# A change to a kernel

A Trainium2 kernel in raw Bass. Each change is traced through the code before it is run; then its result is given, and at the end why.

## The inputs

From the reference program:

~~~python
kernel_name = 'mk_seq_postln_d1_jaxref_r4_dfec09'
_drawn_inputs = setup_inputs
def setup_inputs(seed: int=0):
    np.random.seed(seed)
    _w = jnp.asarray
    def _L0_attn_setup():
        import jax, jax.numpy as jnp
        import numpy as np
        B, T, C = (4, 512, 256)
        NUM_HEADS = 16
        OUT_DIM = 256
        HEAD_DIM = OUT_DIM // NUM_HEADS
        key = jax.random.key(seed)
        kx, kk, kq, kv, kp = jax.random.split(key, 5)
        return {'x': jax.random.normal(kx, (B, T, C), dtype=jnp.float32), 'W_key': jax.random.normal(kk, (OUT_DIM, C), dtype=jnp.float32), 'W_query': jax.random.normal(kq, (OUT_DIM, C), dtype=jnp.float32), 'W_value': jax.random.normal(kv, (OUT_DIM, C), dtype=jnp.float32), 'W_proj': jax.random.normal(kp, (OUT_DIM, OUT_DIM), dtype=jnp.float32)}
    _L0_attn_in = _L0_attn_setup()
    def _L0_ffn_setup():
        import jax, jax.numpy as jnp
        import numpy as np
        DIM = 256
        NUM_EXPERTS = 8
        HIDDEN = 1024
        CAP_FACTOR = 2.0
        B, S = (4, 512)
        key = jax.random.key(seed)
        ks = jax.random.split(key, 6)
        scale_r = 1.0 / np.sqrt(DIM)
        scale_1 = 1.0 / np.sqrt(DIM)
        scale_2 = 1.0 / np.sqrt(HIDDEN)
        return {'x': jax.random.normal(ks[0], (B, S, DIM), dtype=jnp.float32), 'router_w': jax.random.uniform(ks[1], (NUM_EXPERTS, DIM), jnp.float32, -scale_r, scale_r), 'w1': jax.random.uniform(ks[2], (NUM_EXPERTS, DIM, HIDDEN), jnp.float32, -scale_1, scale_1), 'b1': jax.random.uniform(ks[3], (NUM_EXPERTS, HIDDEN), jnp.float32, -scale_1, scale_1), 'w2': jax.random.uniform(ks[4], (NUM_EXPERTS, HIDDEN, DIM), jnp.float32, -scale_2, scale_2), 'b2': jax.random.uniform(ks[5], (NUM_EXPERTS, DIM), jnp.float32, -scale_2, scale_2)}
    _L0_ffn_in = _L0_ffn_setup()
    _d = {'L0_attn_x': _L0_attn_in['x'], 'L0_attn_W_key': _L0_attn_in['W_key'], 'L0_attn_W_query': _L0_attn_in['W_query'], 'L0_attn_W_value': _L0_attn_in['W_value'], 'L0_attn_W_proj': _L0_attn_in['W_proj'], 'L0_ffn_router_w': _L0_ffn_in['router_w'], 'L0_ffn_w1': _L0_ffn_in['w1'], 'L0_ffn_b1': _L0_ffn_in['b1'], 'L0_ffn_w2': _L0_ffn_in['w2'], 'L0_ffn_b2': _L0_ffn_in['b2']}
    _x0 = _d['L0_attn_x']
    _d['L0_attn_x'] = jax.random.normal(jax.random.fold_in(jax.random.key(seed), 1), (8, 512, 256), dtype=_x0.dtype)
    del _x0
    return _d
def setup_inputs(seed=0):
    import zlib
    import numpy as np
    out = dict(_drawn_inputs(seed))
    spreads = {}
    factors = {'L0_ffn_b1': 8.0, 'L0_ffn_b2': 8.0}
    for name, (base, spread) in spreads.items():
        noise = np.random.default_rng([zlib.crc32(name.encode()), seed]).standard_normal(out[name].shape)
        drawn = base * np.exp(spread * noise) if base else spread * noise
        out[name] = jnp.asarray(drawn.astype(out[name].dtype))
    for name, factor in factors.items():
        out[name] = (out[name] * factor).astype(out[name].dtype)
    return out
~~~

## The kernel

This version passes the check below. Parts that the changes do not touch are left out, as marked.

~~~python
import numpy as np
import concourse.bass as bass
from concourse import mybir
from contextlib import ExitStack
F32 = mybir.dt.float32
F32R = mybir.dt.float32r
BF16 = mybir.dt.bfloat16
I32 = mybir.dt.int32
U32 = mybir.dt.uint32
ALU = mybir.AluOpType
ACT = mybir.ActivationFunctionType
AX = mybir.AxisListType
P = 128
B, T, C = 8, 512, 256
H, D = 16, 16
E, HID = 8, 1024
CAP = int(T * 2.0 / E) + 1
KC = C // P
TT = T // P
KH = HID // P
PAIRS = H // 2
GROUPS = H // 4
# ... lines 23 to 33 left out
ST_UNITS = (((0, 0, 0),), ((0, 1, 0), (0, 3, 384)), ((0, 2, 0), (1, 2, 256)), ((1, 0, 0),), ((1, 1, 0), (1, 3, 384)))
UP = len(ST_UNITS)
ST_AT = {(h, kb): (u, c) for u, unit in enumerate(ST_UNITS) for h, kb, c in unit}
# ... lines 37 to 41 left out
ST_RING, N_RING, PT_RING = 3, 2, 4
STAGES = (
    (0, 0, "res", 0, 0), (0, 0, "stack", 1, 1), (0, 2, "qk", 2, 0), (0, 6, "qk", 2, 1), (0, 8, "onorm", -1, 2),
    (1, 1, "onorm", -1, 3), (1, 3, "ot", -1, 0), (1, 4, "ot", -1, 1), (1, 6, "qk", 2, 2), (1, 8, "proj", -1, 0),
    (1, 9, "proj", -1, 1),
    (2, 0, "stack", 2, 0), (2, 1, "onorm", 0, 0), (2, 2, "qk", 2, 3), (2, 4, "v", 2, 0), (2, 6, "x1", -1, 0),
    (2, 7, "v", 2, 1), (2, 9, "x1t", -1, 0),
# ... lines 49 to 57 stand in the diff
            nat_b, nat_0 = (i + 2, 0) if g == 3 else (i + 1, (g + 1) * N_QUARTER)
            for k in range(10):
                if 0 <= i < B:
                    yield "st", i, (2 * g) * UP + k
                if 0 <= nat_b < B:
                    for n in range(N_QUARTER * k // 10, N_QUARTER * (k + 1) // 10):
                        yield "nat", nat_b, nat_0 + n
                group = i * GROUPS + g - 1
                if k in AV_PLACES and 0 <= group < B * GROUPS:
                    yield "av", group, AV_PLACES.index(k)
# ... lines 68 to 76 stand in the diff
        return ctx.enter_context(nc.psum_tensor(name, shape, dt))
    def sem(name):
        return ctx.enter_context(nc.semaphore(name))
# ... lines 80 to 82 left out
    rw = sb("rw", [P, KC, E], F32)
# ... lines 84 to 110 left out
    lg = sb("lg", [P, TT, E], F32)
    lge = sb("lge", [P, TT, E], F32)
# ... lines 113 to 115 left out
    st_ps = [pb(f"st_ps{n}", [P, T]) for n in range(ST_RING)]
    n_ps = [pb(f"n_ps{n}", [P, T]) for n in range(N_RING)]
    av_ps = pb("av_ps", [P, T])
# ... lines 119 to 124 stand in the diff
    consts = sem("consts")
    dve_step = sem("dve_step")
    xt_in = sem("xt_in")
# ... lines 128 to 145 left out
    dve_ready = sem("dve_ready")
    dve_free = sem("dve_free")
    var_ready = sem("var_ready")
    rstd_ready = sem("rstd_ready")
    x1_ready = sem("x1_ready")
# ... lines 151 to 156 stand in the diff
    @block.sync
    def _(sp):
        def load_xt(b):
            sp.dma_start(xt[:, :, :], xt_d[:, b * T:(b + 1) * T].rearrange("(k p) n -> p k n", p=P)).then_inc(xt_in, 16)
        load_xt(0)
        sp.dma_start(pt[:, 0, 0:3, :], wqkv_d.rearrange("(k p) n -> p k n", p=P)).then_inc(w_in, 16)
        sp.dma_start(wp[:, :, :], wp_d.rearrange("(k p) n -> p k n", p=P)).then_inc(w_in, 16)
        sp.dma_start(rw[:, :, :], rw_d.rearrange("(k p) n -> p k n", p=P)).then_inc(w_in, 16)
        for stage, b, n in steps():
            if stage == "split" and b + 1 < B:
                sp.wait_ge(x_split, b + 1)
                load_xt(b + 1)
            elif stage == "res":
                if b >= 2:
                    sp.wait_ge(x1_out, 32 * (b - 1))
                    sp.wait_ge(act_ready, act_no[("x1t", b - 2, 1)] + 1)
                sp.dma_start(res[:, b % 2, :, :], x_d[b * T:(b + 1) * T, :].rearrange("(t p) n -> p t n", p=P)).then_inc(res_in[b % 2], 16)
            elif stage == "qk":
                tile, which, half_ = 4 * b + n, n % 2, n // 2
                sp.wait_ge(qk_first, tile + 1)
                sp.wait_ge(qk_rest, tile + 1)
                if b >= 2:
                    sp.wait_ge(stack_in[half_][b % 2], 16 * (len(K_RUNS) + len(Q_RUNS)) * (b // 2))
                for part in range(3):
                    dst = part_d[which, b % 2, part, :, 8 * half_:8 * half_ + 8, :]
                    sp.dma_start(dst.rearrange("d h n -> h d n"), parts[:, tile % 2, part, :]).then_inc(parts_out[tile % 2], 16)
            elif stage == "stack":
                for parity in range(2):
                    sp.wait_ge(parts_out[parity], 48 * (2 * b + n + 1))
                if b >= 2:
                    sp.wait_ge(st_done, ((b - 2) * PAIRS + 4 * (n + 1)) * UP)
                for which, stack, runs in ((0, qst, Q_RUNS), (1, kst, K_RUNS)):
                    for at, count, first, step in runs:
                        src = part_d[which, b % 2, first:first + 1 + step * (count - 1):max(step, 1), :, 8 * n:8 * n + 8, :]
                        if step == 0:
                            src = src.to_broadcast([count, D, 8, T])
                        sp.dma_start(stack[at * D:(at + count) * D, b % 2, 8 * n:8 * n + 8, :],
                                     src.rearrange("i d h n -> i d (h n)")).then_inc(stack_in[n][b % 2], 16)
            elif stage == "nm":
# ... lines 196 to 206 stand in the diff
        def link(ins):
            made[0] += 1
            ins.then_inc(pool_step, 1)
            pool.wait_ge(pool_step, made[0])
        link(nc.gpsimd.memset(ident[:, :], 0.0))
        link(nc.gpsimd.affine_select(out=ident[:, :], in_=ident[:, :], compare_op=ALU.not_equal, fill=1.0, base=0,
                                     pattern=[[-1, P]], channel_multiplier=1))
        nc.gpsimd.tensor_copy(ident_b[:, :], ident[:, :]).then_inc(consts, 1)
        link(nc.gpsimd.memset(tri[:, :, :], 0.0))
        nc.gpsimd.affine_select(out=tri[:, :, :], in_=tri[:, :, :], compare_op=ALU.is_ge, fill=BIG_NEG, base=0,
                                pattern=[[0, 4], [-1, P]], channel_multiplier=1).then_inc(consts, 1)
        link(nc.gpsimd.memset(half[:, :], -0.5))
        two_ones = float(np.array([0x3F803F80], np.uint32).view(np.float32)[0])
        nc.gpsimd.memset(kst[KQ:KM, :, :, :].rearrange("p a h n -> p (a h n)").bitcast(F32), two_ones).then_inc(consts, 1)
# ... lines 221 to 226 stand in the diff
                pair, u = n // UP, n % UP
                tiles = [c // P for _, _, c in ST_UNITS[u]]
                x = pt[:, (b * PAIRS + pair) % PT_RING, u, :].rearrange("p (j q) -> p j q", q=P)
                x = x[:, tiles[0]:tiles[-1] + 1:max(1, tiles[-1] - tiles[0]), :]
                nc.gpsimd.affine_select(out=x, in_=x, compare_op=ALU.is_ge, fill=0.0, base=0,
                                        pattern=[[0, len(tiles)], [1, P]], channel_multiplier=-1).then_inc(masked, 1)
            elif stage == "qk":
# ... lines 234 to 240 left out
                link(nc.gpsimd.tensor_tensor(qk_r[:, :], qk_f[:, tile % 2, :], parts[:, tile % 2, 0, :], ALU.subtract))
                link(nc.gpsimd.tensor_tensor(parts[:, tile % 2, 1, :], qk_f[:, tile % 2, :], parts[:, tile % 2, 0, :], ALU.subtract))
                nc.gpsimd.tensor_tensor(parts[:, tile % 2, 2, :], qk_r[:, :], parts[:, tile % 2, 1, :], ALU.subtract).then_inc(qk_rest, 1)
            elif stage == "split":
                pool.wait_ge(x_hi, b + 1)
                nc.gpsimd.tensor_tensor(xt_lo[:, :, :], xt[:, :, :], xt_hi[:, :, :].bitcast(F32), ALU.subtract).then_inc(x_split, 1)
            elif stage == "x1":
# ... lines 248 to 250 left out
    def _(act):
        for stage, b, n in steps():
# ... lines 253 to 261 left out
            elif stage == "split":
# ... lines 263 to 266 left out
                nc.scalar.activation(xt_hi[:, :, :], xt[:, :, :], ACT.Copy).then_inc(x_hi, 1)
            elif stage == "av" and n == 3:
                act.wait_ge(av_done, b + 1)
                if b >= 2:
                    last = ("onorm", (b - 2) // GROUPS, (b - 2) % GROUPS)
                    act.wait_ge(dve_ready, dve_no[last] + 1)
                nc.scalar.activation(av_sb[:, b % 2, :], av_ps[:, :], ACT.Copy).then_inc(av_out, 1)
            elif stage == "qk":
# ... lines 275 to 278 left out
                nc.scalar.activation(parts[:, tile % 2, 0, :], act_ps[:, :], ACT.Copy).then_inc(qk_first, 1)
                nc.scalar.activation(qk_f[:, tile % 2, :], act_ps[:, :], ACT.Copy).then_inc(act_free, 1)
            elif stage == "v":
# ... lines 282 to 285 left out
                src = act_ps[:, :].rearrange("p (t h d) -> p t h d", t=2, h=H)
# ... lines 287 to 289 left out
            elif stage == "nm":
                if b >= 1:
                    act.wait_ge(rows_in, 48 * b)
                nc.scalar.activation(nmt[:, :], nm_ps[0:3 * H, 0:T], ACT.Copy).then_inc(act_free, 1)
            elif stage == "ot":
                if b >= 1:
                    act.wait_ge(dve_ready, dve_no[("proj", b - 1, 1)] + 1)
                nc.scalar.activation(o_t[:, n, :], act_ps[:, :], ACT.Copy).then_inc(act_free, 1)
            elif stage == "x1t":
                if b >= 1:
                    act.wait_ge(dve_ready, dve_no[("logit", b - 1, 0)] + 1)
                nc.scalar.activation(x1t[:, n, :], act_ps[:, :], ACT.Copy).then_inc(act_free, 1)
            elif stage == "logit":
                act.wait_ge(dve_free, dve_no[(stage, b, n)] + 1)
                if b >= 1:
                    act.wait_ge(scored, b)
                nc.scalar.activation(lge[:, :, :], lg[:, :, :], ACT.Exp).then_inc(lexp, 1)
    @block.vector
    def _(dve):
        made = [0]
        def link(ins):
            made[0] += 1
            ins.then_inc(dve_step, 1)
            dve.wait_ge(dve_step, made[0])
        dve.wait_ge(w_in, 48)
        raw = pt[:, 0, 0:3, :].rearrange("p a n -> p (a n)").rearrange("p (k n) -> p k n", k=KC)
        link(nc.vector.tensor_copy(w_hi[:, :, :], raw))
        nc.vector.tensor_tensor(w_lo[:, :, :], raw, w_hi[:, :, :].bitcast(F32), ALU.subtract).then_inc(w_split, 1)
        for stage, b, n in steps():
            if stage in BY_DVE:
                dve.wait_ge(dve_ready, dve_no[(stage, b, n)] + 1)
            if stage == "nat":
# ... lines 322 to 324 left out
                src = n_ps[at % N_RING][:, 0:heads * (qb + 1) * P].rearrange("p (h k) -> p h k", h=heads)
                nc.vector.tensor_reduce(out=nmax[:, b % 2, qb, h0:h0 + heads], in_=src, axis=AX.X, op=ALU.max, negate=True).then_inc(max_done, 1)
            elif stage == "nmcut":
# ... lines 328 to 333 left out
                nc.vector.tensor_tensor(nm3[:, :, 2, :], nmax_r[:, :, :], nm3[:, :, 1, :], ALU.subtract).then_inc(nm_parts, 1)
            elif stage == "onorm":
                src = dve_ps[:, :].rearrange("p (t j v) -> p t j v", t=TT, j=4)
# ... lines 337 to 340 left out
                nc.vector.tensor_tensor(dst, src[:, :, :, 0:D], rden[:, :, :].unsqueeze(3).to_broadcast([P, TT, 4, D]), ALU.mult).then_inc(dve_free, 1)
            elif stage == "proj":
                if n == 0:
                    dve.wait_ge(res_in[b % 2], 16 * (b // 2 + 1))
                rows = res[:, b % 2, 2 * n:2 * n + 2, :].rearrange("p t c -> p (t c)")
                nc.vector.scalar_tensor_tensor(out=rows, in0=dve_ps[:, :], scalar=O_SCALE, in1=rows,
                                               op0=ALU.mult, op1=ALU.add).then_inc(dve_free, 1)
                dve.wait_ge(dve_free, dve_no[(stage, b, n)] + 1)
                for t in (2 * n, 2 * n + 1):
                    ins = nc.vector.bn_stats(stats[:, t, :], res[:, b % 2, t, :])
                    if t % 2 == 0:
                        ins.then_inc(dve_step, 1)
                        made[0] += 1
                link(ins)
                for t in (2 * n, 2 * n + 1):
                    ins = nc.vector.bn_aggr(mv[:, t, :], stats[:, t, :])
                    if t % 2 == 0:
                        ins.then_inc(dve_step, 1)
                        made[0] += 1
                link(ins)
                if n == 1:
                    nc.vector.tensor_scalar_add(ve[:, :], mv[:, :, 1], EPS).then_inc(var_ready, 1)
            elif stage == "x1":
                dve.wait_ge(rstd_ready, b + 1)
                for t in range(TT):
                    row = res[:, b % 2, t, :]
                    nc.vector.tensor_scalar(row, row, mv[:, t, 0:1], rstd[:, t:t + 1], ALU.subtract, ALU.mult).then_inc(x1_ready, 1)
            elif stage == "logit":
                src = dve_ps[:, 0:TT * E].rearrange("p (t e) -> p t e", t=TT)
                link(nc.vector.tensor_reduce(out=lmax[:, :], in_=src, axis=AX.X, op=ALU.max))
# ... lines 371 to 376 stand in the diff
                link(nc.vector.reciprocal(linv[:, :], lsum[:, :]))
                nc.vector.tensor_tensor(scores[:, :, b, :], lge[:, :, :], linv[:, :].unsqueeze(2).to_broadcast([P, TT, E]), ALU.mult).then_inc(scored, 1)
    @block.tensor
    def _(pe):
# ... lines 381 to 383 left out
        for stage, b, n in steps():
            if stage in BY_ACT and act_no[(stage, b, n)]:
                pe.wait_ge(act_free, act_no[(stage, b, n)])
            if stage in BY_DVE and dve_no[(stage, b, n)]:
                pe.wait_ge(dve_free, dve_no[(stage, b, n)])
# ... lines 389 to 400 left out
            elif stage == "nat":
# ... lines 402 to 434 left out
            elif stage == "onorm":
# ... lines 436 to 439 left out
                ins.then_inc(dve_ready, 1)
            elif stage == "qk":
                which, half_ = n % 2, n // 2
                pe.wait_ge(x_split, b + 1)
                cols = slice(which * C + half_ * P, which * C + half_ * P + P)
# ... lines 445 to 448 left out
            elif stage == "v":
                for t in range(2):
                    toks = slice((2 * n + t) * P, (2 * n + t + 1) * P)
                    for at, (w, x) in enumerate(((w_hi, xt_hi), (w_hi, xt_lo), (w_lo, xt_hi))):
# ... lines 453 to 456 left out
            elif stage == "nm":
# ... lines 458 to 461 left out
            elif stage == "ot":
                pe.wait_ge(dve_free, dve_no[("onorm", b, 3)] + 1)
                for t in range(TT):
                    ins = nc.tensor.transpose(act_ps[:, t * P:(t + 1) * P], o_nat[:, t, n * P:(n + 1) * P], ident[:, :])
                ins.then_inc(act_ready, 1)
            elif stage == "proj":
                pe.wait_ge(act_free, act_no[("ot", b, 1)] + 1)
                for t in range(2):
                    toks = slice((2 * n + t) * P, (2 * n + t + 1) * P)
                    for k in range(KC):
                        ins = nc.tensor.matmul(dve_ps[:, t * C:(t + 1) * C], o_t[:, k, toks], wp[:, k, :], start=k == 0, stop=k == KC - 1)
                ins.then_inc(dve_ready, 1)
            elif stage == "x1t":
                pe.wait_ge(x1_ready, TT * (b + 1))
# ... lines 476 to 481 stand in the diff
                    for k in range(KC):
                        ins = nc.tensor.matmul(dve_ps[:, t * E:(t + 1) * E], x1t[:, k, t * P:(t + 1) * P], rw[:, k, :],
# ... lines 484 to 532 stand in the diff
    w2_raw = sb("w2_raw", [P, KH, C], F32)
    w1_hi = sb("w1_hi", [P, 2, KC, HID], F32R)
    w1_lo = sb("w1_lo", [P, 2, KC, HID], F32R)
    w2_hi = sb("w2_hi", [P, 2, KH, C], F32R)
    w2_lo = sb("w2_lo", [P, 2, KH, C], F32R)
    tok = sb("tok", [P, TOK_RING, 3, C], F32)
    tt_hi = sb("tt_hi", [P, TOK_RING, KC, 3 * P], F32R)
    tt_lo = sb("tt_lo", [P, TOK_RING, KC, 3 * P], F32R)
    g = sb("g", [P, G_RING, 3 * P], F32)
    h_hi = sb("h_hi", [P, 2, KH, 3 * P], F32R)
    h_lo = sb("h_lo", [P, 2, KH, 3 * P], F32R)
    y = sb("y", [P, B + 1, C], F32)
# ... lines 545 to 547 left out
    ve2 = sb("ve2", [P, 2, TT], F32)
    half2 = sb("half2", [P, TT], F32)
    rstd2 = sb("rstd2", [P, 2, TT], F32)
# ... lines 551 to 564 stand in the diff
    tp_hi = sem("tp_hi")
    tp_lo = sem("tp_lo")
    h_done = sem("h_done")
    g_done = sem("g_done")
    g_hi, g_lo = sem("g_hi"), sem("g_lo")
    y_done = sem("y_done")
    y_out = sem("y_out")
    y_ready = sem("y_ready")
    added = [sem(f"added{n}") for n in range(B + 1)]
    fin_in = [sem(f"fin_in{n}") for n in range(2)]
    fin_step = sem("fin_step")
    fin_var, fin_rstd, fin_done = sem("fin_var"), sem("fin_rstd"), sem("fin_done")
    fin_out = [sem(f"fin_out{n}") for n in range(2)]
    block = ctx.enter_context(nc.Block())
# ... lines 579 to 605 stand in the diff
        for b in range(B):
            sp.wait_ge(added[b], 16 * E)
            sp.wait_ge(added[LEFT], 16 * E)
            if b >= 2:
                sp.wait_ge(fin_out[b % 2], 16 * (b // 2))
            sp.dma_start(fin[:, b % 2, :, :], acc_d[b * T:(b + 1) * T, :].rearrange("(t p) n -> p t n", p=P)).then_inc(fin_in[b % 2], 16)
            if b:
                store(b - 1)
        store(B - 1)
        for n in range(2):
# ... lines 616 to 646 stand in the diff
        for b in range(B):
            pool.wait_ge(fin_var, b + 1)
# ... lines 649 to 715 stand in the diff
                    dve.wait_ge(y_done, 3 * (q - 1))
                hi = h_hi[:, q % 2, n, 0:cols]
                nc.vector.tensor_copy(hi, g[:, at % G_RING, 0:cols]).then_inc(g_hi, 1)
# ... lines 719 to 742 stand in the diff
            for t in range(TT):
                nc.vector.bn_stats(stats2[:, t, :], fin[:, b % 2, t, :]).then_inc(fin_step, 1)
            dve.wait_ge(fin_step, 2 * TT * b + TT)
# ... lines 746 to 750 left out
            for t in range(TT):
                row = fin[:, b % 2, t, :]
                nc.vector.tensor_scalar(row, row, mv2[:, b % 2, t, 0:1], rstd2[:, b % 2, t:t + 1], ALU.subtract, ALU.mult).then_inc(fin_done, 1)
# ... lines 754 to 767 stand in the diff
                    if q:
                        pe.wait_ge(tp_lo, KC * (q - 1) + k + 1)
                    for at, j in enumerate(tiles):
                        rows = rows_of(j)
# ... lines 772 to 783 stand in the diff
                terms = [(w, x, k) for w, x in ((w1_hi, tt_hi), (w1_hi, tt_lo), (w1_lo, tt_hi)) for k in range(KC)]
                for i, (w, x, k) in enumerate(terms):
                    ins = nc.tensor.matmul(h_ps[at % H_RING][:, 0:cols], w[:, e % 2, k, units], x[:, q % TOK_RING, k, 0:cols],
                                           start=i == 0, stop=i == len(terms) - 1)
                ins.then_inc(h_done, 1)
            elif stage == "down":
                at, rows = 3 * q + n, rows_of(tiles[n])
# ... lines 791 to 797 stand in the diff
                terms = [(x, w, m) for m in range(KH) for x, w in ((h_hi, w2_hi), (h_lo, w2_hi), (h_hi, w2_lo))]
                for i, (x, w, m) in enumerate(terms):
                    ins = nc.tensor.matmul(y_ps[at % Y_RING][0:rows, 0:C], x[:, q % 2, m, toks], w[:, e % 2, m, :],
                                           start=i == 0, stop=i == len(terms) - 1)
                ins.then_inc(y_done, 1)
def build(nc, xt_d, x_d, wqkv_d, wp_d, rw_d, w1_d, b1_d, w2_d, b2_d, out_d):
# ... lines 804 to 815 stand in the diff
    from concourse.bass_utils import run_bass_kernel_spmd
    x = np.asarray(L0_attn_x).reshape(B * T, C)
    wqkv = np.concatenate([np.asarray(L0_attn_W_query).T, np.asarray(L0_attn_W_key).T, np.asarray(L0_attn_W_value).T], axis=1)
    arrays = {
# ... lines 820 to 825 left out
        "in_b1": np.asarray(L0_ffn_b1).reshape(E, KH, P).transpose(2, 0, 1).reshape(P, E * KH),
# ... lines 827 to 829 left out
    arrays = {n: np.ascontiguousarray(a) for n, a in arrays.items()}
    nc = bacc.Bacc("TRN2", target_bir_lowering=False, num_devices=1)
    args = [nc.dram_tensor(n, a.shape, mybir.dt.from_np(a.dtype), kind="ExternalInput").ap() for n, a in arrays.items()]
    out = nc.dram_tensor("out_0", (B * T, C), F32, kind="ExternalOutput").ap()
    build(nc, *args, out)
    r = run_bass_kernel_spmd(nc, [arrays], core_ids=[0])
    return r.results[0]["out_0"].reshape(B, T, C)
~~~

## The check

Each version is built for the chip and then run in the instruction-level simulator with its race detector on. The run must end, and the outputs must be finite and agree with the reference within bounds. A version can fail by a data race, a semaphore race, a deadlock, NaN or inf, wrong values, a read of memory that it has not written, or a refusal by the build. The simulator fills memory that was never written with NaN and refuses most reads of bytes that still belong to an earlier tile.

## Change 1, to the kernel above

~~~diff
--- before.py
+++ after.py
@@ -49,9 +49,11 @@
     (3, 0, "nmcut", 1, 0), (3, 1, "onorm", 0, 1), (3, 2, "nm", 1, 0), (3, 3, "x1t", -1, 1), (3, 5, "logit", -1, 0), (3, 7, "split", 3, 0),
     (3, 9, "score", -1, 0),
 )
+EARLY = 6
+ROUNDS = -(-CAP // 8)
 AV_PLACES = (4, 5, 6, 7)
 BY_ACT = ("qk", "v", "nm", "ot", "x1t")
-BY_DVE = ("onorm", "proj", "logit")
+BY_DVE = ("onorm", "proj", "logit", "pick", "picked")
 def steps():
     for i in range(-3, B + 1):
         for g in range(4):
@@ -68,9 +70,22 @@
                 for gg, kk, stage, ahead, n in STAGES:
                     if (gg, kk) == (g, k) and 0 <= i + ahead < B:
                         yield stage, i + ahead, n
+                place = 10 * g + k
+                if i == B - 1 and place == 1:
+                    yield "pick", 0, 0
+                if i == B - 1 and place >= 3 and place % 2 and (place - 3) // 2 < ROUNDS:
+                    yield "round", 0, (place - 3) // 2
+                if i == B - 1 and place == 2 * ROUNDS + 3:
+                    yield "picked", 0, 0
 def numbers(stages):
     return {x: n for n, x in enumerate(x for x in steps() if x[0] in stages)}
-def attention(nc, ctx, xt_d, x_d, wqkv_d, wp_d, rw_d, x1_d, acc_d, ident, scores):
+def pick_round(nc, link, pool, best, at, r):
+    src, eight = pool[r % 2], slice(8 * r, 8 * r + 8)
+    link(nc.vector.max(best[:, eight], src[:, :]))
+    link(nc.vector.max_index(at[:, eight], best[:, eight], src[:, :]))
+    if r + 1 < ROUNDS:
+        link(nc.vector.match_replace(pool[(r + 1) % 2][:, :], best[:, eight], src[:, :], -1.0))
+def attention(nc, ctx, xt_d, x_d, wqkv_d, wp_d, rw_d, x1_d, acc_d, ident, scores, chosen):
     def sb(name, shape, dt):
         return ctx.enter_context(nc.sbuf_tensor(name, shape, dt))
     def pb(name, shape, dt=F32):
@@ -119,6 +134,12 @@
     act_ps = pb("act_ps", [P, T])
     dve_ps = pb("dve_ps", [P, T])
     nm_ps = act_ps[:, :].bitcast(BF16)
+    early = EARLY * E
+    row_pool = [sb(f"row_pool{n}", [early, T], F32) for n in range(2)]
+    best = sb("best", [early, 8 * ROUNDS], F32)
+    best_at = sb("best_at", [early, 8 * ROUNDS], U32)
+    best_f = sb("best_f", [early, 8 * ROUNDS], F32)
+    base_i = sb("base_i", [P, EARLY, E], I32)
     w_in = sem("w_in")
     w_split = sem("w_split")
     pool_step = sem("pool_step")
@@ -151,6 +172,9 @@
     x1_out = sem("x1_out")
     lexp = sem("lexp")
     scored = sem("scored")
+    best_ready = sem("best_ready")
+    left_in = sem("left_in")
+    bases = sem("bases")
     part_d = nc.dram_tensor("part_d", [2, 2, 3, D, H, T], BF16).ap()
     act_no, dve_no = numbers(BY_ACT), numbers(BY_DVE)
     block = ctx.enter_context(nc.Block())
@@ -196,11 +220,16 @@
                 sp.wait_ge(act_free, act_no[(stage, b, n)] + 1)
                 for at in range(3):
                     sp.dma_start(qst[KQ + at:KQ + at + 1, b % 2, :, :], nmt[at * H:(at + 1) * H, :]).then_inc(rows_in, 16)
+            elif stage == "picked":
+                sp.wait_ge(best_ready, 1)
+                sp.dma_start(chosen["left_f"][0:EARLY, :], best_f[:, P:P + 1]).then_inc(left_in, 16)
+                sp.dma_start(chosen["left_gate"][0:EARLY, :], best[:, P:P + 1]).then_inc(left_in, 16)
             elif stage == "x1":
                 sp.wait_ge(x1_ready, TT * (b + 1))
                 for dst in (x1_d, acc_d):
                     sp.dma_start(dst[b * T:(b + 1) * T, :].rearrange("(t p) n -> p t n", p=P), res[:, b % 2, :, :]).then_inc(x1_out, 16)
         sp.wait_ge(x1_out, 32 * B)
+        sp.wait_ge(left_in, 32)
     @block.gpsimd
     def _(pool):
         made = [0]
@@ -221,6 +250,7 @@
         pool.wait_ge(consts, 3)
         link(nc.gpsimd.memset(vaug[:, :, :, :, D:VW], 0.0))
         nc.gpsimd.memset(vaug[:, :, :, :, D:D + 1], 1.0).then_inc(consts, 1)
+        nc.gpsimd.iota(base_i[:, :, :], pattern=[[T, EARLY], [0, E]], base=0, channel_multiplier=0).then_inc(bases, 1)
         for stage, b, n in steps():
             if stage == "st":
                 pool.wait_ge(exp_done, (b * PAIRS * UP) + n + 1)
@@ -371,6 +401,18 @@
                 if b >= 1:
                     dve.wait_ge(lexp, b)
                 nc.vector.tensor_tensor(lg[:, :, :], src, lmax[:, :].unsqueeze(2).to_broadcast([P, TT, E]), ALU.subtract).then_inc(dve_free, 1)
+            elif stage == "pick":
+                nc.vector.tensor_copy(row_pool[0][:, :], dve_ps[0:early, :]).then_inc(dve_free, 1)
+                dve.wait_ge(dve_free, dve_no[(stage, b, n)] + 1)
+            elif stage == "round":
+                pick_round(nc, link, row_pool, best, best_at, n)
+                if n == ROUNDS - 1:
+                    nc.vector.tensor_copy(best_f[:, :], best_at[:, :]).then_inc(best_ready, 1)
+            elif stage == "picked":
+                dve.wait_ge(bases, 1)
+                src = dve_ps[:, 0:2 * early].rearrange("p (a b e) -> p a b e", a=2, b=EARLY)
+                link(nc.vector.tensor_tensor(chosen["tok_no"][:, 0:EARLY, :], src[:, 0, :, :], base_i[:, :, :], ALU.add))
+                nc.vector.tensor_copy(chosen["gate"][:, 0:EARLY, :], src[:, 1, :, :]).then_inc(dve_free, 1)
             elif stage == "score":
                 dve.wait_ge(lexp, b + 1)
                 link(nc.vector.tensor_reduce(out=lsum[:, :], in_=lge[:, :, :], axis=AX.X, op=ALU.add))
@@ -476,6 +518,16 @@
                 for t in range(TT):
                     ins = nc.tensor.transpose(act_ps[:, t * P:(t + 1) * P], res[:, b % 2, t, n * P:(n + 1) * P], ident[:, :])
                 ins.then_inc(act_ready, 1)
+            elif stage == "pick":
+                pe.wait_ge(scored, EARLY)
+                for t in range(TT):
+                    ins = nc.tensor.transpose(dve_ps[0:early, t * P:(t + 1) * P],
+                                              scores[:, t, 0:EARLY, :].rearrange("p b e -> p (b e)"), ident[:, :])
+                ins.then_inc(dve_ready, 1)
+            elif stage == "picked":
+                pe.wait_ge(best_ready, 1)
+                nc.tensor.transpose(dve_ps[:, 0:early], best_f[:, 0:P], ident[0:early, 0:early])
+                nc.tensor.transpose(dve_ps[:, early:2 * early], best[:, 0:P], ident[0:early, 0:early]).then_inc(dve_ready, 1)
             elif stage == "logit":
                 pe.wait_ge(act_free, act_no[("x1t", b, 1)] + 1)
                 for t in range(TT):
@@ -484,49 +536,75 @@
                                                start=k == 0, stop=k == KC - 1)
                 ins.then_inc(dve_ready, 1)
 LEFT = B
-CHUNKS = ((0, 1, LEFT), (2, 3, 4), (5, 6, 7))
-NQ = E * len(CHUNKS)
-ROUNDS = -(-CAP // 8)
-H_RING, Y_RING, TOK_RING, G_RING = 3, 3, 3, 3
-def chunk(q):
-    tiles = CHUNKS[q % len(CHUNKS)]
-    return q // len(CHUNKS), tiles, sum(rows_of(j) for j in tiles)
+CHUNKS = ((0, 1, 2), (3, 4, 5), (6, 7, LEFT))
+NC = len(CHUNKS)
+LATE = B - EARLY
+JOBS = [(0, 0), (0, 1), (1, 0), (1, 1), (0, 2), (1, 2)] + [(e, c) for e in range(2, E) for c in range(NC)]
+NQ = len(JOBS)
+H_RING, Y_RING, TOK_RING, G_RING = 3, 2, 3, 3
+DOWN_AT = (2, 5, 8)
 def rows_of(tile):
     return B if tile == LEFT else P
+def job(q):
+    e, c = JOBS[q]
+    return e, CHUNKS[c], sum(rows_of(j) for j in CHUNKS[c])
+def cuts_at():
+    first = {e: JOBS.index((e, 0)) for e in range(E)}
+    last = {e: max(q for q, (ee, _) in enumerate(JOBS) if ee == e) for e in range(E)}
+    return {e: first[e] - 2 for e in range(1, E) if e != 2}, last
+CUT_AT, LAST_JOB = cuts_at()
 def expert_steps():
+    rounds = 0
+    yield "cut1", 0, 0
     yield "turn", 0, 0
+    yield "cut2", 0, 0
     yield "turn", 1, 0
-    for m in range(KH):
-        yield "up", 0, m
-    for q in range(NQ):
+    for q in range(-1, NQ):
         for m in range(KH + 1):
             if q + 1 < NQ and m < KH:
                 yield "up", q + 1, m
-            if m == 1 and q % 3 == 0 and q // 3 + 1 < E:
-                yield "cut1", q // 3 + 1, 0
-            if m == 1 and q % 3 == 1 and q // 3 + 1 < E:
-                yield "cut2", q // 3 + 1, 0
-            if m == 4 and q + 2 < NQ:
+            for e, at in CUT_AT.items():
+                if at == q and m in (1, 4):
+                    yield "cut1" if m == 1 else "cut2", e, 0
+            if q < 3 and rounds < ROUNDS and (m % 3 != 2 or q == 2):
+                yield "round", 0, rounds
+                rounds += 1
+                if rounds == ROUNDS:
+                    yield "picked", 0, 0
+            if q >= 0 and m == 4 and q + 2 < NQ:
                 yield "turn", q + 2, 0
-            if m in (2, 5, 8):
+            if q >= 0 and m in DOWN_AT:
                 yield "down", q, m // 3
-def experts(nc, ctx, x1_d, acc_d, w1_d, b1_d, w2_d, b2_d, out_d, ident, scores):
+        if q >= 0 and LAST_JOB[1] > q == LAST_JOB[0]:
+            yield "cut1", 2, 0
+            yield "cut2", 2, 0
+def adds_before():
+    count, out = [0] * (B + 1), {}
+    for q, (e, c) in enumerate(JOBS):
+        for j in CHUNKS[c]:
+            others = [x for x in (range(B + 1) if j == LEFT else (j, LEFT))]
+            out[q, j] = {x: sum(1 for qq in range(q) if x in CHUNKS[JOBS[qq][1]] and JOBS[qq][0] != e) for x in others}
+            for x in others:
+                if x != j:
+                    out[q, j][x] = max([n + 1 for n, qq in enumerate([qq for qq in range(q) if x in CHUNKS[JOBS[qq][1]]])
+                                        if JOBS[qq][0] != e], default=0)
+            count[j] += 1
+    return out
+ADDS = adds_before()
+def experts(nc, ctx, x1_d, acc_d, w1_d, b1_d, w2_d, b2_d, out_d, ident, scores, chosen):
     def sb(name, shape, dt):
         return ctx.enter_context(nc.sbuf_tensor(name, shape, dt))
     def sem(name):
         return ctx.enter_context(nc.semaphore(name))
-    R = B * E
-    pool_s = [sb(f"pool_s{n}", [R, T], F32) for n in range(2)]
-    vals = sb("vals", [R, 8 * ROUNDS], F32)
-    idx = sb("idx", [R, 8 * ROUNDS], U32)
-    idx_f = sb("idx_f", [R, 8 * ROUNDS], F32)
-    base_i = sb("base_i", [P, B, E], I32)
+    late = LATE * E
+    tok_no, gate, left_f, left_gate = (chosen[n] for n in ("tok_no", "gate", "left_f", "left_gate"))
+    row_pool = [sb(f"late_pool{n}", [late, T], F32) for n in range(2)]
+    best = sb("late_best", [late, 8 * ROUNDS], F32)
+    best_at = sb("late_best_at", [late, 8 * ROUNDS], U32)
+    best_f = sb("late_best_f", [late, 8 * ROUNDS], F32)
+    base_i = sb("late_base_i", [P, LATE, E], I32)
     lbase_i = sb("lbase_i", [B, E], I32)
-    tok_no = sb("tok_no", [P, B, E], U32)
-    gate = sb("gate", [P, B, E], F32)
-    left_f = sb("left_f", [B, E], F32)
     left_no = sb("left_no", [B, E], U32)
-    left_gate = sb("left_gate", [B, E], F32)
     b1 = sb("b1", [P, E, KH], F32)
     b2 = sb("b2", [P, E, C], F32)
     w1_raw = sb("w1_raw", [P, KC, HID], F32)
@@ -551,14 +629,18 @@
     h_ps = [ctx.enter_context(nc.psum_tensor(f"h_ps{n}", [P, T], F32)) for n in range(H_RING)]
     y_ps = [ctx.enter_context(nc.psum_tensor(f"y_ps{n}", [P, T], F32)) for n in range(Y_RING)]
     tp_ps = [ctx.enter_context(nc.psum_tensor(f"tp_ps{n}", [P, T], F32)) for n in range(KC)]
-    sel_t = sem("sel_t")
-    sel_step = sem("sel_step")
-    bases = sem("bases")
-    sel_f = sem("sel_f")
-    left_in = sem("left_in")
-    sel_done = sem("sel_done")
+    pick_ps = ctx.enter_context(nc.psum_tensor("pick_ps", [P, T], F32))
+    rows_ready = sem("rows_ready")
+    rows_taken = sem("rows_taken")
+    dve_step2 = sem("dve_step2")
+    bases = sem("bases2")
+    best_ready = sem("best_ready2")
+    best_t = sem("best_t")
+    left_in = sem("left_in2")
+    picked = sem("picked")
     bias_in = sem("bias_in")
     w1_in, w2_in = sem("w1_in"), sem("w2_in")
+    w1_top, w2_top = sem("w1_top"), sem("w2_top")
     w1_cut, w2_cut = sem("w1_cut"), sem("w2_cut")
     tok_in = [sem(f"tok_in{n}") for n in range(TOK_RING)]
     tp_done = sem("tp_done")
@@ -579,27 +661,26 @@
     @block.sync
     def _(sp):
         def load_w1(e):
+            if e:
+                sp.wait_ge(w1_cut, e)
             sp.dma_start(w1_raw[:, :, :], w1_d[e].rearrange("(k p) n -> p k n", p=P)).then_inc(w1_in, 16)
         def load_w2(e):
+            if e:
+                sp.wait_ge(w2_cut, e)
             sp.dma_start(w2_raw[:, :, :], w2_d[e].rearrange("(k p) n -> p k n", p=P)).then_inc(w2_in, 16)
         load_w1(0)
         load_w2(0)
         sp.dma_start(b1[:, :, :], b1_d.rearrange("p (e m) -> p e m", e=E)).then_inc(bias_in, 16)
         sp.dma_start(b2[:, :, :], b2_d.rearrange("e c -> (e c)").rearrange("(o n) -> o n", o=1).to_broadcast([P, E * C])).then_inc(bias_in, 16)
-        sp.wait_ge(w1_cut, 2)
-        load_w1(1)
-        sp.wait_ge(w2_cut, 2)
-        load_w2(1)
-        sp.wait_ge(sel_f, 1)
-        sp.dma_start(left_f[:, :], idx_f[:, P:P + 1]).then_inc(left_in, 16)
-        sp.dma_start(left_gate[:, :], vals[:, P:P + 1]).then_inc(left_in, 16)
         for stage, q, n in expert_steps():
             if stage == "cut1" and q + 1 < E:
-                sp.wait_ge(w1_cut, 2 * (q + 1))
                 load_w1(q + 1)
             elif stage == "cut2" and q + 1 < E:
-                sp.wait_ge(w2_cut, 2 * (q + 1))
                 load_w2(q + 1)
+            elif stage == "picked":
+                sp.wait_ge(best_ready, 1)
+                sp.dma_start(left_f[EARLY:B, :], best_f[:, P:P + 1]).then_inc(left_in, 16)
+                sp.dma_start(left_gate[EARLY:B, :], best[:, P:P + 1]).then_inc(left_in, 16)
         def store(b):
             sp.wait_ge(fin_done, TT * (b + 1))
             sp.dma_start(out_d[b * T:(b + 1) * T, :].rearrange("(t p) n -> p t n", p=P), fin[:, b % 2, :, :]).then_inc(fin_out[b % 2], 16)
@@ -616,31 +697,33 @@
             sp.wait_ge(fin_out[n], 16 * B // 2)
     @block.gpsimd
     def _(pool):
-        nc.gpsimd.iota(base_i[:, :, :], pattern=[[T, B], [0, E]], base=0, channel_multiplier=0).then_inc(bases, 1)
-        nc.gpsimd.iota(lbase_i[:, :], pattern=[[0, E]], base=0, channel_multiplier=T).then_inc(bases, 1)
-        nc.gpsimd.memset(half2[:, :], -0.5).then_inc(bases, 1)
-        pool.wait_ge(sel_done, 4)
         def choice(e, j):
             return left_no[:, e:e + 1] if j == LEFT else tok_no[:, j, e:e + 1]
         def gather(q):
-            e, tiles, _ = chunk(q)
+            e, tiles, _ = job(q)
             if q >= TOK_RING:
                 pool.wait_ge(tp_done, KC * (q - TOK_RING + 1))
+            if LEFT in tiles:
+                pool.wait_ge(picked, 2)
             for at, j in enumerate(tiles):
                 nc.gpsimd.indirect_dma_start(tok[0:rows_of(j), q % TOK_RING, at, :], None, x1_d[:, :],
                                              bass.IndirectOffsetOnAxis(ap=choice(e, j), axis=0)).then_inc(tok_in[q % TOK_RING], 16)
-        for q in range(TOK_RING):
-            gather(q)
+        gather(0)
+        gather(1)
+        nc.gpsimd.iota(base_i[:, :, :], pattern=[[T, LATE], [0, E]], base=EARLY * T, channel_multiplier=0).then_inc(bases, 1)
+        nc.gpsimd.iota(lbase_i[:, :], pattern=[[0, E]], base=0, channel_multiplier=T).then_inc(bases, 1)
+        nc.gpsimd.memset(half2[:, :], -0.5).then_inc(bases, 1)
+        gather(2)
         for stage, q, n in expert_steps():
             if stage == "turn" and TOK_RING <= q + 1 < NQ:
                 gather(q + 1)
             elif stage == "down":
-                e, tiles, _ = chunk(q)
+                e, tiles, _ = job(q)
                 j = tiles[n]
                 pool.wait_ge(y_ready, 3 * q + n + 1)
-                if e:
-                    for other in (range(B + 1) if j == LEFT else (j, LEFT)):
-                        pool.wait_ge(added[other], 16 * e)
+                for other, count in ADDS[q, j].items():
+                    if count:
+                        pool.wait_ge(added[other], 16 * count)
                 nc.gpsimd.indirect_dma_start(acc_d[:, :], bass.IndirectOffsetOnAxis(ap=choice(e, j), axis=0),
                                              y[0:rows_of(j), j, :], None, compute_op=ALU.add).then_inc(added[j], 16)
         pool.wait_ge(bases, 3)
@@ -649,67 +732,62 @@
             nc.gpsimd.tensor_tensor(rstd2[:, b % 2, :], ve2[:, b % 2, :], half2[:, :], ALU.pow).then_inc(fin_rstd, 1)
     @block.scalar
     def _(act):
-        act.wait_ge(bias_in, 32)
         for stage, q, n in expert_steps():
             if stage == "turn":
-                _, _, cols = chunk(q)
+                _, _, cols = job(q)
                 for k in range(KC):
                     act.wait_ge(tp_done, KC * q + k + 1)
                     if q >= TOK_RING:
                         act.wait_ge(h_done, KH * (q - TOK_RING + 1))
                     nc.scalar.activation(tt_hi[:, q % TOK_RING, k, 0:cols], tp_ps[k][:, 0:cols], ACT.Copy).then_inc(tp_hi, 1)
             elif stage == "up":
-                e, _, cols = chunk(q)
+                e, _, cols = job(q)
                 at = KH * q + n
+                if at == 0:
+                    act.wait_ge(bias_in, 32)
                 act.wait_ge(h_done, at + 1)
                 if at >= G_RING:
                     act.wait_ge(g_lo, at - G_RING + 1)
                 nc.scalar.activation(g[:, at % G_RING, 0:cols], h_ps[at % H_RING][:, 0:cols], ACT.Gelu,
                                      bias=b1[:, e, n:n + 1]).then_inc(g_done, 1)
+            elif stage in ("cut1", "cut2"):
+                raw, hi, came, done = (w1_raw, w1_hi, w1_in, w1_top) if stage == "cut1" else (w2_raw, w2_hi, w2_in, w2_top)
+                if q >= 2:
+                    act.wait_ge(y_done, 3 * (LAST_JOB[q - 2] + 1))
+                act.wait_ge(came, 16 * (q + 1))
+                nc.scalar.activation(hi[:, q % 2, :, :], raw[:, :, :], ACT.Copy).then_inc(done, 1)
     @block.vector
     def _(dve):
         made = [0]
         def link(ins):
             made[0] += 1
-            ins.then_inc(sel_step, 1)
-            dve.wait_ge(sel_step, made[0])
-        def cut(raw, hi, lo, ready):
-            nc.vector.tensor_copy(hi, raw).then_inc(ready, 1)
-        dve.wait_ge(sel_t, 1)
-        link(nc.vector.tensor_copy(pool_s[0][:, :], y_ps[0][0:R, :]))
-        for r in range(ROUNDS):
-            src, best = pool_s[r % 2], slice(8 * r, 8 * r + 8)
-            link(nc.vector.max(vals[:, best], src[:, :]))
-            nc.vector.max_index(idx[:, best], vals[:, best], src[:, :]).then_inc(sel_step, 1)
-            made[0] += 1
-            if r + 1 < ROUNDS:
-                link(nc.vector.match_replace(pool_s[(r + 1) % 2][:, :], vals[:, best], src[:, :], -1.0))
-        dve.wait_ge(sel_step, made[0])
-        nc.vector.tensor_copy(idx_f[:, :], idx[:, :]).then_inc(sel_f, 1)
-        dve.wait_ge(w1_in, 16)
-        nc.vector.tensor_copy(w1_hi[:, 0, :, :], w1_raw[:, :, :]).then_inc(w1_cut, 1)
-        dve.wait_ge(w1_cut, 1)
-        nc.vector.tensor_tensor(w1_lo[:, 0, :, :], w1_raw[:, :, :], w1_hi[:, 0, :, :].bitcast(F32), ALU.subtract).then_inc(w1_cut, 1)
-        dve.wait_ge(w2_in, 16)
-        nc.vector.tensor_copy(w2_hi[:, 0, :, :], w2_raw[:, :, :]).then_inc(w2_cut, 1)
-        dve.wait_ge(w2_cut, 1)
-        nc.vector.tensor_tensor(w2_lo[:, 0, :, :], w2_raw[:, :, :], w2_hi[:, 0, :, :].bitcast(F32), ALU.subtract).then_inc(w2_cut, 1)
-        dve.wait_ge(sel_t, 3)
-        dve.wait_ge(bases, 3)
-        nc.vector.tensor_tensor(tok_no[:, :, :], y_ps[1][:, 0:R].rearrange("p (b e) -> p b e", b=B), base_i[:, :, :], ALU.add).then_inc(sel_done, 1)
-        nc.vector.tensor_copy(gate[:, :, :], y_ps[2][:, 0:R].rearrange("p (b e) -> p b e", b=B)).then_inc(sel_done, 1)
-        dve.wait_ge(left_in, 32)
-        nc.vector.tensor_tensor(left_no[:, :], left_f[:, :], lbase_i[:, :], ALU.add).then_inc(sel_done, 2)
-        dve.wait_ge(bias_in, 32)
+            ins.then_inc(dve_step2, 1)
+            dve.wait_ge(dve_step2, made[0])
         for stage, q, n in expert_steps():
             if stage == "turn":
-                _, _, cols = chunk(q)
+                _, _, cols = job(q)
                 for k in range(KC):
                     dve.wait_ge(tp_hi, KC * q + k + 1)
                     nc.vector.tensor_tensor(tt_lo[:, q % TOK_RING, k, 0:cols], tp_ps[k][:, 0:cols],
                                             tt_hi[:, q % TOK_RING, k, 0:cols].bitcast(F32), ALU.subtract).then_inc(tp_lo, 1)
+            elif stage == "round":
+                if n == 0:
+                    dve.wait_ge(rows_ready, 1)
+                    nc.vector.tensor_copy(row_pool[0][:, :], pick_ps[0:late, :]).then_inc(rows_taken, 1)
+                    dve.wait_ge(rows_taken, 1)
+                pick_round(nc, link, row_pool, best, best_at, n)
+                if n == ROUNDS - 1:
+                    nc.vector.tensor_copy(best_f[:, :], best_at[:, :]).then_inc(best_ready, 1)
+            elif stage == "picked":
+                dve.wait_ge(best_t, 1)
+                dve.wait_ge(bases, 3)
+                src = pick_ps[:, 0:2 * late].rearrange("p (a b e) -> p a b e", a=2, b=LATE)
+                link(nc.vector.tensor_copy(gate[:, EARLY:B, :], src[:, 1, :, :]))
+                nc.vector.tensor_tensor(tok_no[:, EARLY:B, :], src[:, 0, :, :], base_i[:, :, :], ALU.add).then_inc(picked, 1)
+                dve.wait_ge(left_in, 32)
+                nc.vector.tensor_tensor(left_no[:, :], left_f[:, :], lbase_i[:, :], ALU.add).then_inc(picked, 1)
             elif stage == "up":
-                _, _, cols = chunk(q)
+                _, _, cols = job(q)
                 at = KH * q + n
                 dve.wait_ge(g_done, at + 1)
                 if q >= 2 and n == 0:
@@ -719,24 +797,22 @@
                 dve.wait_ge(g_hi, at + 1)
                 nc.vector.tensor_tensor(h_lo[:, q % 2, n, 0:cols], g[:, at % G_RING, 0:cols], hi.bitcast(F32), ALU.subtract).then_inc(g_lo, 1)
             elif stage == "down":
-                e, tiles, _ = chunk(q)
+                e, tiles, _ = job(q)
                 j, at = tiles[n], 3 * q + n
-                rows = rows_of(j)
+                rows, before = rows_of(j), sum(j in CHUNKS[c] for _, c in JOBS[:q])
                 dve.wait_ge(y_done, at + 1)
-                if e:
-                    dve.wait_ge(added[j], 16 * e)
+                if at == 0:
+                    dve.wait_ge(bias_in, 32)
+                if before:
+                    dve.wait_ge(added[j], 16 * before)
                 nc.vector.tensor_tensor(y[0:rows, j, :], y_ps[at % Y_RING][0:rows, 0:C], b2[0:rows, e, :], ALU.add).then_inc(y_out, 1)
                 dve.wait_ge(y_out, at + 1)
                 by = left_gate[:, e:e + 1] if j == LEFT else gate[:, j, e:e + 1]
                 nc.vector.tensor_scalar(y[0:rows, j, :], y[0:rows, j, :], by, None, ALU.mult).then_inc(y_ready, 1)
             elif stage in ("cut1", "cut2"):
-                raw, hi, lo, came, done = ((w1_raw, w1_hi, w1_lo, w1_in, w1_cut) if stage == "cut1" else
-                                           (w2_raw, w2_hi, w2_lo, w2_in, w2_cut))
-                if q >= 2:
-                    dve.wait_ge(y_done, 3 * 3 * (q - 1))
-                dve.wait_ge(came, 16 * (q + 1))
-                nc.vector.tensor_copy(hi[:, q % 2, :, :], raw[:, :, :]).then_inc(done, 1)
-                dve.wait_ge(done, 2 * q + 1)
+                raw, hi, lo, top, done = ((w1_raw, w1_hi, w1_lo, w1_top, w1_cut) if stage == "cut1" else
+                                          (w2_raw, w2_hi, w2_lo, w2_top, w2_cut))
+                dve.wait_ge(top, q + 1)
                 nc.vector.tensor_tensor(lo[:, q % 2, :, :], raw[:, :, :], hi[:, q % 2, :, :].bitcast(F32), ALU.subtract).then_inc(done, 1)
         for b in range(B):
             dve.wait_ge(fin_in[b % 2], 16 * (b // 2 + 1))
@@ -754,14 +830,10 @@
     @block.tensor
     def _(pe):
         for t in range(TT):
-            ins = nc.tensor.transpose(y_ps[0][0:R, t * P:(t + 1) * P], scores[:, t, :, :].rearrange("p b e -> p (b e)"), ident[:, :])
-        ins.then_inc(sel_t, 1)
-        pe.wait_ge(sel_f, 1)
-        nc.tensor.transpose(y_ps[1][:, 0:R], idx_f[:, 0:P], ident[0:R, 0:R]).then_inc(sel_t, 1)
-        nc.tensor.transpose(y_ps[2][:, 0:R], vals[:, 0:P], ident[0:R, 0:R]).then_inc(sel_t, 1)
-        pe.wait_ge(sel_done, 4)
+            ins = nc.tensor.transpose(pick_ps[0:late, t * P:(t + 1) * P], scores[:, t, EARLY:B, :].rearrange("p b e -> p (b e)"), ident[:, :])
+        ins.then_inc(rows_ready, 1)
         for stage, q, n in expert_steps():
-            e, tiles, cols = chunk(q) if stage in ("turn", "up", "down") else (0, (), 0)
+            e, tiles, cols = job(q) if stage in ("turn", "up", "down") else (0, (), 0)
             if stage == "turn":
                 pe.wait_ge(tok_in[q % TOK_RING], 48 * (q // TOK_RING + 1))
                 for k in range(KC):
@@ -772,12 +844,16 @@
                         ins = nc.tensor.transpose(tp_ps[k][:, at * P:at * P + rows], tok[0:rows, q % TOK_RING, at, k * P:(k + 1) * P],
                                                   ident[0:rows, 0:rows])
                     ins.then_inc(tp_done, 1)
+            elif stage == "picked":
+                pe.wait_ge(best_ready, 1)
+                nc.tensor.transpose(pick_ps[:, 0:late], best_f[:, 0:P], ident[0:late, 0:late])
+                nc.tensor.transpose(pick_ps[:, late:2 * late], best[:, 0:P], ident[0:late, 0:late]).then_inc(best_t, 1)
             elif stage == "up":
                 at = KH * q + n
                 if n == 0:
                     pe.wait_ge(tp_hi, KC * (q + 1))
                     pe.wait_ge(tp_lo, KC * (q + 1))
-                    pe.wait_ge(w1_cut, 2 * (e + 1))
+                    pe.wait_ge(w1_cut, e + 1)
                 if at >= H_RING:
                     pe.wait_ge(g_done, at - H_RING + 1)
                 units = slice(n * P, (n + 1) * P)
@@ -791,7 +867,7 @@
                 if n == 0:
                     pe.wait_ge(g_hi, KH * (q + 1))
                     pe.wait_ge(g_lo, KH * (q + 1))
-                    pe.wait_ge(w2_cut, 2 * (e + 1))
+                    pe.wait_ge(w2_cut, e + 1)
                 if at >= Y_RING:
                     pe.wait_ge(y_out, at - Y_RING + 1)
                 toks = slice(n * P, n * P + rows)
@@ -804,12 +880,20 @@
     x1_d = nc.dram_tensor("x1", [B * T, C], F32).ap()
     acc_d = nc.dram_tensor("acc", [B * T, C], F32).ap()
     with ExitStack() as both:
-        ident = both.enter_context(nc.sbuf_tensor("ident", [P, P], F32))
-        scores = both.enter_context(nc.sbuf_tensor("scores", [P, TT, B, E], F32))
+        def sb(name, shape, dt):
+            return both.enter_context(nc.sbuf_tensor(name, shape, dt))
+        ident = sb("ident", [P, P], F32)
+        scores = sb("scores", [P, TT, B, E], F32)
+        chosen = {
+            "tok_no": sb("tok_no", [P, B, E], U32),
+            "gate": sb("gate", [P, B, E], F32),
+            "left_f": sb("left_f", [B, E], F32),
+            "left_gate": sb("left_gate", [B, E], F32),
+        }
         with ExitStack() as ctx:
-            attention(nc, ctx, xt_d, x_d, wqkv_d, wp_d, rw_d, x1_d, acc_d, ident, scores)
+            attention(nc, ctx, xt_d, x_d, wqkv_d, wp_d, rw_d, x1_d, acc_d, ident, scores, chosen)
         with ExitStack() as ctx:
-            experts(nc, ctx, x1_d, acc_d, w1_d, b1_d, w2_d, b2_d, out_d, ident, scores)
+            experts(nc, ctx, x1_d, acc_d, w1_d, b1_d, w2_d, b2_d, out_d, ident, scores, chosen)
 def kernel(L0_attn_x, L0_attn_W_key, L0_attn_W_query, L0_attn_W_value, L0_attn_W_proj,
            L0_ffn_router_w, L0_ffn_w1, L0_ffn_b1, L0_ffn_w2, L0_ffn_b2):
     import concourse.bacc as bacc
~~~

### Trace

1. Hunks in order.
 - Constants: `EARLY = 6`, `ROUNDS`, and "pick"/"picked" added to `BY_DVE`.
 - `steps()` yields pick, round and picked at i = 7. `pick_round` is new.
 - Attention gains `row_pool`, `best`, `best_at`, `best_f`, `base_i` and semaphores `best_ready`, `left_in`, `bases`. DVE and PE get branches that use `dve_ps`.
 - Experts: `CHUNKS`, `JOBS`, `CUT_AT`, `ADDS` and Y_RING 2 are new, as are `pick_ps`, the late selection and `w1_top`/`w2_top`. ACT now does the high cuts, and the waits on `added` change.
 - `build`: `chosen` is shared by both halves.

2. Placement of the early rounds. CAP = int(512*2/8)+1 = 129, so ROUNDS = 17. At i = 7, place 1 gives pick. Places 3, 5, ..., 35 give rounds 0 to 16, and place 37 gives picked. The largest place is 39, so every round occurs, and picked follows round 16.

3. Are scores 0 to 5 written when PE does pick? "score" has ahead -1 at (3,9), so batch 5 is scored at i = 6, place 39. PE has `pe.wait_ge(scored, EARLY)`, which needs 6. Batch 6 is scored at i = 7, place 39, into different bytes. Closed by that wait.

4. `dve_ps` is shared with onorm, proj and logit. PE waits `dve_free >= dve_no` before each BY_DVE stage, and DVE waits `dve_ready >= dve_no + 1`. Pick and picked each increment both once: the last transpose raises `dve_ready`, and the row_pool copy or the gate copy raises `dve_free`. The counts agree with `numbers(BY_DVE)`. Logit at place 35 comes between rounds, but rounds use SBUF only.

5. Chain inside `pick_round`: max, max_index and match_replace each go through `link`, which waits for completion. Round 16 omits match_replace, then `best_f` is copied and raises `best_ready`. By then `best` is complete too, so the PE transposes and both SP DMAs are ordered. Shapes: transpose [48,128] to [128,48] with `ident[0:48,0:48]`; DMA of 48 elements to `left_f[0:6,:]`, 6*8 = 48. SP ends with `sp.wait_ge(left_in, 32)`.

6. Could SP or PE block on `best_ready` in a cycle? Both reach it at place 37; DVE reaches round 16 at place 35, needing only earlier work of the other engines. No cycle. In picked, DVE waits `bases` 1, from an iota that Pool issues before its loop. Later i = 8 stages make PE wait on `dve_free` past the gate copy.

7. PSUM: attention keeps 3+2+1+1+1 = 8 banks; experts have h 3, y 2, tp 2, pick 1 = 8. SBUF growth in attention is 4096 + 3*544 + 192 = 5920 bytes per partition, plus up to 576 moved to the shared scope. Many declarations are left out, so the total cannot be formed.

8. Job order: (0,0),(0,1),(1,0),(1,1),(0,2),(1,2), then experts 2 to 7 in threes; NQ = 24. `first` is 0, 2, 6, 9, ...; CUT_AT is 1:0, 3:7, 4:10, ..., 7:19. Expert 2 is cut after outer step 4. LAST_JOB is 0:4, 1:5, 2:8.

9. Does a cut overwrite weights in use? Expert 2, slot 0: ACT waits `y_done >= 3*(4+1) = 15`, and the fifteenth down is yielded just before. Expert 3 waits 18 at outer 7; expert 4 waits 27 at outer 10. Since PE matmuls complete in program order, as the Trainium skill's TensorE page states, those downs also cover the ups. DVE's low half waits `top`, inheriting this. Raw refill waits `w1_cut >= e`, raised by the low cut, which followed ACT's read. PE's `w1_cut >= e + 1` matches one increment per expert. ACT Copy into F32R is also how `xt_hi` is made.

10. Late rounds: m = 0,1,3,4,6,7 give six rounds each at outer -1 and 0, then five at outer 1; round 16 and picked land at outer 1, m = 6. Turn 3 is at outer 1, m = 4, and makes Pool issue gather(4), the first with LEFT, which waits `picked >= 2`.

11. Does Pool, blocked there, hold up DVE before picked? DVE has turn 3, ups of job 2 and down (1,1) on the way. Turn 3 needs gather(3), issued at turn 2. Down (1,1) is tile 4, with `before` = 0, so it waits on no `added`. PE's `y_out` comes from DVE. SP's earlier cut waits reach only `w2_cut >= 2`, met at outer 0. `bases` 3 precedes gather(2). So DVE reaches picked, and Pool is released.

12. Late data: PE overwrites `pick_ps` only after `best_ready`, which follows the row copy. `gate` is linked; `tok_no` and `left_no` each raise `picked`, so 2 needs both complete. `left_no` reads rows 0 to 5 from attention and 6, 7 after `left_in` 32. Jobs 0 to 3 touch tiles 0 to 5 only, which attention filled.

13. Accumulating DMAs: the Trainium skill's DMA page warns that an accumulate beside another access of the same bytes loses writes. Are interleaved experts still ordered? q=2, tile 0: waits added[0] >= 16. q=4, LEFT, e=0: tile 0 jobs before are q0 (same expert) and q2, so index 1 gives 2, wait 32; tiles 1 to 5 likewise; 6 and 7 zero. q=5, LEFT, e=1: added[0] >= 16, added[6] >= 16, added[LEFT] >= 16. q=6, tile 0: added[0] >= 32 and added[LEFT] >= 32. q=8, LEFT, e=2: added[0] >= 32. Last expert: LEFT waits 7 earlier adds. Same-expert tiles choose disjoint tokens.

14. Can one wait on `added[x]` be met by a mixture of increments? Each new add on tile j is issued only after all its earlier ones reached full count, so an earlier DMA is complete before the next raises the semaphore. DVE's rewrite of `y[j]` waits `16 * before`, for instance 16 for job 2 tile 0, raised by job 0.

15. Rings: y slots wait `y_out >= at - 1`, consistent with two banks. tok slot 0 is reused by job 3 after `tp_done >= 2`. LEFT stays third in its chunk, so cols = 264 and its slice starts at 256. The final loads wait `added` 16*8. ACT's first bias use waits `bias_in` at `at == 0`; DVE's first b2 use waits it too.

16. Forecast: no fault was met. The riskiest new access is the interleaved accumulation of the LEFT tile for expert 0 against expert 1's tiles, closed by `pool.wait_ge(added[other], 16 * count)`. What remains uncertain is attention's SBUF total and the unprinted lines. A pass is expected.

Verdict before the run: it passes the check (chance of passing: 86 in 100).

### Result

The version passed the check.

## Why change 1 passed

A near version deadlocked:

~~~text
DeadlockException: Deadlock detected!
simulate(): machine quiescent with 5 timeline(s) still parked — deadlock:
  Core 0: ACT waits for PE, PE waits for DVE, DVE waits for ACT.
  Core 0: ACT is stuck at I-8781 (EventSemaphore, just before kernel.py:748): h_done (Sem161) is 48 and must be >= 49. PE I-11687 (Matmult, kernel.py:859) would add 1, but comes 6 instructions after I-11681, where PE is stuck; 143 more instructions would add to it.
[cut]
~~~

From that version to this one:

~~~diff
--- before.py
+++ after.py
@@ -552,5 +552,5 @@
     first = {e: JOBS.index((e, 0)) for e in range(E)}
     last = {e: max(q for q, (ee, _) in enumerate(JOBS) if ee == e) for e in range(E)}
-    return {e: max(first[e] - 2, last[e - 2] + 1 if e >= 2 else 0) for e in range(1, E)}, last
+    return {e: first[e] - 2 for e in range(1, E) if e != 2}, last
 CUT_AT, LAST_JOB = cuts_at()
 def expert_steps():
@@ -576,4 +576,7 @@
             if q >= 0 and m in DOWN_AT:
                 yield "down", q, m // 3
+        if q >= 0 and LAST_JOB[1] > q == LAST_JOB[0]:
+            yield "cut1", 2, 0
+            yield "cut2", 2, 0
 def adds_before():
     count, out = [0] * (B + 1), {}
~~~

The schedule could most easily have broken at the cut of expert 2's weights. PE, ACT and DVE each walk `expert_steps()` in order, so a step that produces a value must be yielded before any step at which one of the engines that make the value waits for it, directly or through another engine.

Job 6 is `(2, 0)`. Its first up makes PE run `pe.wait_ge(w1_cut, e + 1)`, which needs 3. This version yields cut1 and cut2 of expert 2 after outer step 4, under `LAST_JOB[1] > q == LAST_JOB[0]` (5 > 4 == 4). That is ahead of `up 6, 0`, the first yield of outer step 5. The `y_done` wait inside the cut, 3 * (4 + 1) = 15, is met by downs already yielded.

The near version put expert 2 at `max(4, 5)` = 5, so cut1 came at m = 1 of outer step 5, after `up 6, 0` and `up 6, 1`. ACT then parked on `h_done` 48, needing 49 = 8 * 6 + 1. DVE parked behind ACT, likely on `g_done`, and PE behind DVE, likely on `w1_cut`. All other cut positions agree between the two versions. The deciding rule, in-order streams around a wait cycle, comes from the code and the message.

The trace in hindsight. The forecast was right. Step 8 placed the cut, "Expert 2 is cut after outer step 4", but step 9 tested only whether the cut or the raw refill overwrites data in use. It matched the `w1_cut` counts without asking whether ACT and DVE meet that cut before the ups of job 6, the point the near version's deadlock turns on. Step 11 ran such a progress check for the late selection, not for the cuts. Step 7 could not form the SBUF total, because declarations are left out; the pass settles that the build fits. The pass also supports the LEFT accumulation order of steps 13 and 14 in the simulator; a chip run is not run.

To carry over. When a step that prepares data moves in a schedule that several in-order engines walk, check both that it comes after the last use of the slot and that every engine that takes part in it meets it before the first step at which that engine would wait, directly or through another engine, for its result.
